# A change to a kernel

A Trainium2 kernel in raw Bass. Each change is traced through the code before it is run; then its result is given, and at the end why.

## The inputs

From the reference program:

~~~python
kernel_name = 'mk_seq_postln_d1_jaxref_r8_7d66d2'
~~~

The reference program's inputs, by name, type and shape:

~~~text
L0_attn_x: float32 [4, 1024, 256]
L0_attn_in_proj_w: float32 [1160, 256]
L0_attn_conv_w: float32 [640, 4]
L0_attn_conv_b: float32 [640]
L0_attn_dt_bias: float32 [8]
L0_attn_A_log: float32 [8]
L0_attn_D: float32 [8]
L0_attn_ssm_norm_w: float32 [512]
L0_attn_out_proj_w: float32 [256, 512]
L0_attn_norm_mamba_w: float32 [256]
L0_attn_norm_moe_w: float32 [256]
L0_attn_gate_w: float32 [8, 256]
L0_attn_w1: float32 [8, 1024, 256]
L0_attn_w2: float32 [8, 256, 1024]
L0_attn_sp1_w: float32 [128, 256]
L0_attn_sp1_b: float32 [128]
L0_attn_sp2_w: float32 [128, 128]
L0_attn_sp2_b: float32 [128]
L0_attn_harm_w: float32 [5, 128]
L0_attn_harm_b: float32 [5]
L0_attn_unc_w: float32 [1, 128]
L0_attn_unc_b: float32 [1]
L0_attn_tox_w: float32 [1, 128]
L0_attn_tox_b: float32 [1]
L0_ffn_w_gate: int8 [256, 1024]
L0_ffn_w_up: int8 [256, 1024]
L0_ffn_w_down: int8 [1024, 256]
L0_ffn_s_gate: float32 [1024]
L0_ffn_s_up: float32 [1024]
L0_ffn_s_down: float32 [256]
~~~

## The kernel

This version passes the check below. Parts that the changes do not touch are left out, as marked.

~~~python
from contextlib import ExitStack
import concourse.bass as bass
from concourse import mybir
F32 = mybir.dt.float32
F32R = mybir.dt.float32r
I32 = mybir.dt.int32
U32 = mybir.dt.uint32
I8 = mybir.dt.int8
ALU = mybir.AluOpType
ACT = mybir.ActivationFunctionType
AX = mybir.AxisListType
P = 128
D = 256
KD = D // P
B, L = 4, 1024
T = B * L
# ... lines 17 to 19 left out
NH = 8
# ... lines 21 to 28 left out
NG = T // GT
NE = 8
FF = 1024
KF = FF // P
ROWS = 256
RT = ROWS // P
REGION = T + ROWS
RMS_EPS = 1e-6
LN_EPS = 1e-5
A_LOG_MAX = 80.0
DECAY_MIN = -1e30
SMALL = 1.0 / 64
# ... lines 41 to 49 stand in the diff
SPLITS = 4
def bcast(ap, dim, n):
    ap = ap.unsqueeze(dim)
# ... lines 53 to 55 left out
def flat(ap):
    return ap.rearrange("p a b -> p (a b)")
def wait(eng, sem, value):
# ... lines 59 to 65 stand in the diff
FUSED, X1_BUFS = 4, 3
class Pass:
    def __init__(self, eng, sem):
        self.eng, self.sem, self.times, self.total = eng, sem, 1, 0
    def __call__(self):
        self.eng.sem_inc(self.sem, 1)
        self.total += self.times
    def done(self):
        self.eng.wait_ge(self.sem, self.total)
class Link:
    def __init__(self, eng, sem, base):
        self.eng, self.sem, self.base, self.n = eng, sem, base, 0
    def __call__(self, instruction, passed=None):
        self.n += 1
        instruction.then_inc(self.sem, 1)
        self.eng.wait_ge(self.sem, self.base + self.n)
# ... lines 82 to 91 left out
def whole_layer(nc, io, dram, cst, routing, lasting, out):
    ctx, mamba_mem, expert_mem, ffn_mem = ExitStack(), ExitStack(), ExitStack(), ExitStack()
    with ctx:
# ... lines 95 to 97 left out
        half, zero1, zeros, table = cst["half"], cst["zero1"], cst["zeros"], routing["table"]
        moe_w = cst["moe_w"]
        rows_all, gap_all = routing["rows"], routing["gap"]
        with mamba_mem:
            def sb(name, shape, dt=F32):
                return mamba_mem.enter_context(nc.sbuf_tensor(name, shape, dt))
            z_act = sb("z_act", [P, 2, CH, DI])
            x_in = sb("x_in", [P, X_INS, CH, D])
# ... lines 106 to 154 left out
            run = sb("run", [P, CH + 1, NE])
# ... lines 156 to 159 left out
            row_u = sb("row_u", [P, 2, CH * 2], U32)
            iota_e = sb("iota_e", [P, NE])
            base_e = sb("base_e", [P, NE])
# ... lines 163 to 168 stand in the diff
        ffn_w = cst["ffn_w"] = lasting("ffn_w", [P, FFN_W], F32R)
        W1, W2 = KD * FF, KF * D
        with expert_mem:
            def sb(name, shape, dt=F32):
                return expert_mem.enter_context(nc.sbuf_tensor("e_" + name, shape, dt))
            y_rows = sb("y_rows", [P, RT, D])
# ... lines 175 to 180 left out
            x_rows = sb("x_rows", [P, RT, D])
            x_hi = sb("x_hi", [P, KD, ROWS], F32R)
            x_lo = sb("x_lo", [P, KD, ROWS], F32R)
            eh_hi = sb("h_hi", [P, KF, ROWS], F32R)
            eh_lo = sb("h_lo", [P, KF, ROWS], F32R)
# ... lines 186 to 188 left out
            e_bank = [expert_mem.enter_context(nc.psum_tensor(f"e_bank{i}", [P, 512], F32)) for i in range(7)]
        with ffn_mem:
            def sb(name, shape, dt=F32):
                return ffn_mem.enter_context(nc.sbuf_tensor("f_" + name, shape, dt))
# ... lines 193 to 201 left out
            f_back = sb("back", [P, 2, CH, 2, D])
# ... lines 203 to 208 left out
            fx_hi = sb("x_hi", [P, 2, KD, GT], F32R)
            fx_lo = sb("x_lo", [P, 2, KD, GT], F32R)
# ... lines 211 to 219 left out
        share, pairs, half_w, part_w = routing["share"], KF // 2, (W1 + W2) // 2, (W1 + W2) // SPLITS
        h_ps, ext_ps, ey_ps = e_bank[0:KF // 2], e_bank[KF // 2], e_bank[KF // 2 + 1:]
# ... lines 222 to 228 left out
        s = {n: sem(n) for n in (
# ... lines 230 to 239 left out
            "xres_stored", "xm_sent0", "xm_sent1", "counts_link", "back_filled")}
        es = {n: sem("e_" + n) for n in (
            "w_in", "w0_split", "w_split", "w_ready", "pad_filled", "x_in", "xt_done", "x_hi_ready",
            "x_lo_ready", "h_done", "h_act_ready", "h_hi_ready", "h_lo_ready", "y_done", "y_out",
            "y_stored", "pool_passed", "pe_passed", "w8_in", "share_exp", "share_link", "ffn_w_ready")}
        fs = {n: sem("f_" + n) for n in (
            "scales_in", "back_in0", "back_in1", "res_in0", "res_in1", "mixed_one", "mixed_both",
            "mix_stats", "mix_moments", "var_ready", "rs_ready", "shift_ready", "x1_ready",
            "xt_done", "x_hi_ready", "x_lo_ready", "gate_done", "up_done", "gate_ready", "fused_ready",
            "f_hi_ready", "f_lo_ready", "down_done", "y_scaled", "y_ready", "y_stats", "y_moments",
            "var2_ready", "rs2_ready", "shift2_ready", "out_ready", "out_stored0", "out_stored1",
            "end_scaled", "end_added", "end_stats", "end_moments", "end_var", "end_rs", "end_shift", "end_out")}
        block = ctx.enter_context(nc.Block())
# ... lines 253 to 265 stand in the diff
            return (1, 0, 0, 1, 0)[i]
        def seg_bank(c, h):
            return (1 - h, 1 - h, h, 1 - h)[c]
        @block.sync
        def _(sp):
            def load(g):
                wait(sp, s["xres_ready"], CH * (g - X_INS + 1))
                sp.dma_start(x_in[:, g % X_INS], io["x"][g]).then_inc(s[f"x_loaded{g % X_INS}"], 16)
# ... lines 274 to 276 left out
            def store(g):
                wait(sp, s["xres_stored"], 16 * g)
                sp.wait_ge(s["xres_ready"], CH * (g + 1))
                sp.dma_start(dram["x_res"][g], x_res[:, g % 2]).then_inc(s["xres_stored"], 16)
# ... lines 281 to 289 left out
                .then_inc(s["small_in"], 16)
            for dst, src in ((d_col, "d_col"), (ssm_w, "ssm_w"), (moe_w, "moe_w"), (gate_w, "gate_w"), (w_out, "out_w")):
                sp.dma_start(dst[:], io[src]).then_inc(s["small_in"], 16)
            load(2)
            project(0)
            project(1)
            for n in range(T * 2 // ROWS, MAX_ITEMS):
                sp.dma_start(dram["back"][n * ROWS:(n + 1) * ROWS, :].rearrange("(r p) d -> p r d", p=P), zeros[:])\
                    .then_inc(s["back_filled"], 16)
            def rows_in(row, i):
                sp.wait_ge(es["xt_done"], i + 1)
                sp.dma_start(x_rows[:], dram["sent"][bass.ds(row, ROWS), :].rearrange("(r p) d -> p r d", p=P))\
                    .then_inc(es["x_in"], 16)
            for g in range(NG):
                if g + 2 < NG:
                    project(g + 2)
                if g == NG - 1:
# ... lines 307 to 309 left out
                    rows_in(0, 0)
                    sp.wait_ge(s["seg_done"], 2 * NQ)
                    sp.dma_start(w8[:].bitcast(I32), io["ffn_w"]).then_inc(es["w8_in"], 16)
# ... lines 313 to 319 left out
            for e in range(NE):
                row = sp.value_load(table[0:1, PAD_ROW + e:PAD_ROW + e + 1], min_val=e * REGION,
                                    max_val=e * REGION + T)
# ... lines 323 to 325 left out
            sp.wait_ge(s["counts_link"], 1 + COUNT_LINKS)
            sent_by(sp, NG)
            sp.wait_ge(s["xres_stored"], 16 * NG)
            def f_fetch(g):
                if g >= 2:
                    sp.wait_ge(fs["mixed_one"], g - 1)
                sp.dma_start(f_res[:, g % 2], dram["x_res"][g]).then_inc(fs[f"res_in{g % 2}"], 16)
            def f_store(g):
                sp.wait_ge(fs["out_ready"], g + 1)
                sp.dma_start(out[g], f_out[:, g % 2]).then_inc(fs[f"out_stored{g % 2}"], 16)
            f_fetch(0)
# ... lines 337 to 349 stand in the diff
                rows_in((NE - 1) * REGION + (done + k) * ROWS, ended + k)
            sp.wait_ge(s["c_moved0"], 16 * NG // 2)
            sp.wait_ge(s["c_moved1"], 16 * NG // 2)
            sp.wait_ge(s["back_filled"], 16 * (MAX_ITEMS - T * 2 // ROWS))
            for g in range(2, NG):
                f_fetch(g)
            for g in range(NG - 1):
                f_store(g)
            for j, (c, end) in enumerate(PIECES):
                sp.wait_ge(fs["end_out"], j + 1)
                sp.dma_start(out[NG - 1][:, c:end], f_out[:, 1, c:end]).then_inc(fs["out_stored1"], 16)
# ... lines 361 to 363 left out
        def _(pool):
# ... lines 365 to 368 left out
            for n, op, mult, step in (("ident", ALU.not_equal, 1, -1), ("le", ALU.is_ge, -1, 1),
# ... lines 370 to 397 left out
            def decayed_state(q):
                pool.wait_ge(s["state_ready"], keeps(q))
                pool.wait_ge(s["pex_ready"], q // CH + 1)
                at = 2 * CH * NH + q % CH * NH // 2
# ... lines 402 to 425 left out
            def split(e, par):
                pool.wait_ge(es["w_in"], 16 * (e + 1))
                pool_passed()
                for n in range(2):
                    t = slice(n * half_w, (n + 1) * half_w)
                    nc.gpsimd.tensor_copy(ew_hi[par][:, t], stage[:, t]).then_inc(es["w_split"], 1)
                    pool.wait_ge(es["w_split"], 2 * e + n - 1)
                    nc.gpsimd.tensor_tensor(ew_lo[par][:, t], stage[:, t], ew_hi[par][:, t].bitcast(F32),
                                            ALU.subtract).then_inc(es["w_ready"], 1)
# ... lines 435 to 468 left out
            with pool.Fori(1, NE // 2) as pair:
                for par in range(2):
                    e = 2 * pair + par
                    freed = pool.value_load(table[0:1, bass.ds(FIRST - 1 + e, 1)], min_val=0,
                                            max_val=MAX_ITEMS + EARLY)
# ... lines 474 to 482 left out
            def f_gather(g, share_of=range(2 * CH)):
                if g >= 2:
                    pool.wait_ge(fs["mixed_both"], g - 1)
                for n in share_of:
                    at = 2 * CH * g + n
# ... lines 488 to 496 left out
            ended = pool.value_load(table[0:1, FIRST + NE:FIRST + NE + 1], min_val=EARLY,
                                    max_val=MAX_ITEMS + EARLY)
# ... lines 499 to 525 left out
        def _(act):
# ... lines 527 to 535 left out
            def h_parts(g):
                if g == 0:
                    act.wait_ge(s["conv_in"], 16 * CONV_DMAS)
                for k in range(KD):
                    act.wait_ge(s["ht_done"], KD * g + k + 1)
                    nc.scalar.activation(h_hi[:, k], proj_ps[1 - k][:], ACT.Copy, scale=nm_w[:, k:k + 1])\
                        .then_inc(s["h_hi_ready"], 1)
# ... lines 543 to 568 left out
            def conv_out(g, i):
# ... lines 570 to 574 left out
                nc.scalar.activation(xbc[:, g % 2, k, :], conv[:, n % CONVS], ACT.Silu).then_inc(s["xbc_ready"], 1)
            def z_out(g, c):
# ... lines 577 to 579 left out
                nc.scalar.activation(z_act[:, g % 2, c, :], proj_ps[1 - c % 2][:], ACT.Silu).then_inc(s["z_ready"], 1)
            def rank_out(g):
                act.wait_ge(s["rank_done"], g + 1)
                wait(act, s["rows_ready"], g)
                nc.scalar.activation(rank_in[:], rank_ps[g], ACT.Copy).then_inc(s["rank_read"], 1)
            def b_out(q):
                act.wait_ge(s["m_ready"], q + 1)
                wait(act, s["state_done"], keeps(q - 1))
                nc.scalar.activation(b_tok[:, q % 2, NS:2 * NS], bt_ps, ACT.Copy).then_inc(s["b_ready"], 1)
# ... lines 589 to 594 left out
            def yt_out(q):
                act.wait_ge(s["yt_done"], q + 1)
                wait(act, s["out_done"], q)
                nc.scalar.activation(flat(y_t[:]), yt_ps[:], ACT.Copy).then_inc(s["yt_ready"], 1)
# ... lines 599 to 611 left out
            def xmt_out(q):
                act.wait_ge(s["xmt_done"], q + 1)
                wait(act, s["logit_done"], q)
                nc.scalar.activation(xm_t[:], xmt_ps[q], ACT.Copy).then_inc(s["xmt_ready"], 1)
# ... lines 616 to 618 left out
            act.sem_inc(es["y_out"], 1)
            act.sem_inc(es["y_stored"], 16)
            def split_first(n):
                act.wait_ge(es["w_in"], 16)
                t = slice(n * part_w, (n + 1) * part_w)
                nc.scalar.activation(ew_hi[0][:, t], stage[:, t], ACT.Copy).then_inc(es["w0_split"], 1)
            def x_parts(i):
                act.wait_ge(es["xt_done"], i + 2)
                for k in range(KD):
                    nc.scalar.activation(x_hi[:, k], ext_ps[:, k * ROWS:(k + 1) * ROWS], ACT.Copy,
                                         scale=moe_w[:, k:k + 1]).then_inc(es["x_hi_ready"], 1)
            def silu(i, p):
                act.wait_ge(es["h_done"], pairs * i + p + 1)
                if p == 0:
                    act.wait_ge(es["y_done"], i + 1)
                nc.scalar.activation(flat(eh_hi[:, 2 * p:2 * p + 2]), h_ps[p][:], ACT.Silu)\
# ... lines 635 to 647 stand in the diff
                ahead, scan = 0 <= g < NG, 0 <= it < NQ
                if 0 <= it - 2:
                    normalize(it - 2)
# ... lines 651 to 721 left out
            x_parts(0)
# ... lines 723 to 728 left out
            for i in range(EARLY):
                for p in range(pairs):
                    silu(i, p)
                    if i == 0 and p == 2:
                        rank_out(NG - 1)
# ... lines 734 to 755 stand in the diff
                                             scale=tile[:, 1, c:c + 1])
                i.then_inc(fs[done], 1)
            def f_scale1(g):
# ... lines 759 to 767 left out
            def fx_parts(g):
                for k in range(KD):
                    act.wait_ge(fs["xt_done"], KD * g + k + 1)
                    nc.scalar.activation(fx_hi[:, g % 2, k], fxt_ps[k][:], ACT.Copy).then_inc(fs["x_hi_ready"], 1)
            def f_part(n):
                act.wait_ge(fs["fused_ready"], n + 1)
                nc.scalar.activation(f_hi[:, n // KF % 2, n % KF], f_fused[:, n % FUSED], ACT.Copy)\
# ... lines 775 to 781 stand in the diff
                if k == LAST - 1:
                    f_scale1(0)
                for p in range(pairs):
                    silu(i, p)
                if k < LAST - 1:
# ... lines 787 to 793 stand in the diff
                    act.wait_ge(es["y_stored"], 16 * (ended + LAST + 1))
                act.wait_ge(fs["gate_done"], n + 1)
                if n >= 2:
                    act.wait_ge(fs["fused_ready"], n - 1)
                nc.scalar.activation(f_gate[:, f % 2], gate_ps[f % 2][:], ACT.Silu, scale=f_s_gu[:, 0, f:f + 1])\
# ... lines 799 to 817 left out
        def _(pe):
            mm = nc.tensor.matmul
# ... lines 820 to 841 left out
            def tile(g, i):
                n = KC * g + i
                if i == 0:
                    if g == 0:
                        pe.wait_ge(s["w_split"], 4)
                    pe.wait_ge(s["h_lo_ready"], KD * (g + 1))
# ... lines 848 to 876 left out
            def sums(g):
# ... lines 878 to 885 left out
                mm(to, side[:, 0:2 * NS], la[:, g % 2, :, NH // 2:], start=False, stop=True).then_inc(s["cum_done"], 1)
            def seg(g, c, halves=range(2)):
                q = CH * g + c
                for h in halves:
# ... lines 890 to 896 left out
                    elif g + 1 < NG and c == 2:
                        pe.wait_ge(s["h_lo_ready"], KD * (g + 2))
# ... lines 899 to 983 left out
            def ranks(g):
# ... lines 985 to 987 left out
                mm(rank_ps[g][:, 0:32], lt[:], flat(hot[:, 2]), start=True, stop=True)
                mm(rank_ps[g][:, 32:64], ones[:], flat(hot[:, 2]), start=True, stop=True).then_inc(s["rank_done"], 1)
            pe_passed = Pass(pe, es["pe_passed"])
            pe.wait_ge(s["constants_ready"], 1)
            pe.sem_inc(es["xt_done"], 1)
            pe.sem_inc(es["y_done"], 1)
            def x_transposes(i):
                pe.wait_ge(es["x_in"], 16 * (i + 1))
                for k in range(KD):
                    for r in range(RT):
# ... lines 998 to 1022 stand in the diff
                        t = slice(r * P, (r + 1) * P)
                        out = ey_ps[r][:, 0:D]
                        mm(out, eh_hi[:, k, t], w2h[:, k], start=k == 0, stop=False)
                        mm(out, eh_hi[:, k, t], w2l[:, k], start=False, stop=False)
                        m = mm(out, eh_lo[:, k, t], w2h[:, k], start=False, stop=k == KF - 1)
                m.then_inc(es["y_done"], 1)
# ... lines 1029 to 1092 left out
            for i in range(EARLY):
                pe.wait_ge(es["x_lo_ready"], KD * (i + 1))
                for p in range(pairs):
                    pe.wait_ge(es["h_lo_ready"], pairs * i + 1)
                    up(0, p, NG - 1 if i == 0 and p == 3 else None)
                    if i == 0 and p == 0:
                        xm_transposes(NQ - 1)
                    if i == 0 and p == 1:
                        gate_logits(NQ - 1)
                x_transposes(i + 1)
# ... lines 1103 to 1112 stand in the diff
                    for p in range(pairs):
                        pe.wait_ge(es["h_lo_ready"], pairs * i + 1)
# ... lines 1115 to 1121 stand in the diff
                if g:
                    pe.wait_ge(fs["x_lo_ready"], KD * g)
                for k in range(KD):
# ... lines 1125 to 1127 left out
                    i.then_inc(fs["xt_done"], 1)
            def f_unit(g, f):
                n = KF * g + f
                t = slice(f * P, (f + 1) * P)
                if f == 0:
                    pe.wait_ge(fs["x_lo_ready"], KD * (g + 1))
                for w_t, ps, done, freed in ((wg, gate_ps, "gate_done", "gate_ready"),
# ... lines 1135 to 1140 left out
                    i.then_inc(fs[done], 1)
# ... lines 1142 to 1156 left out
            ended = pe.value_load(table[0:1, FIRST + NE:FIRST + NE + 1], min_val=EARLY,
                                  max_val=MAX_ITEMS + EARLY)
            for k in range(LAST):
                i = ended + k
                pe.wait_ge(es["x_lo_ready"], KD * (i + 1))
                for p in range(pairs):
                    pe.wait_ge(es["h_lo_ready"], pairs * i + 1)
# ... lines 1164 to 1181 left out
        def _(dve):
            tt, stt, ts = nc.vector.tensor_tensor, nc.vector.scalar_tensor_tensor, nc.vector.tensor_scalar
            dve.sem_inc(es["h_lo_ready"], 1)
# ... lines 1185 to 1203 left out
            def h_parts(g):
                for k in range(KD):
                    dve.wait_ge(s["h_hi_ready"], KD * g + k + 1)
                    stt(h_lo[:, k], proj_ps[1 - k][:], nm_w[:, k:k + 1], h_hi[:, k].bitcast(F32),
                        ALU.mult, ALU.subtract).then_inc(s["h_lo_ready"], 1)
            def scales():
                dve.wait_ge(s["iota_ready"], 2)
                dve.wait_ge(s["small_in"], 16 * SMALL_DMAS)
                nc.vector.tensor_copy(run[:, 0, :], base_e[:]).then_inc(s["counts_link"], 1)
# ... lines 1213 to 1219 left out
            def softplus_in(g):
# ... lines 1221 to 1224 left out
                stt(soft[:, 1], v, -1.0, v, ALU.mult, ALU.min).then_inc(s["soft_in"], 1)
# ... lines 1226 to 1266 left out
            def middle(q):
# ... lines 1268 to 1285 left out
                tt(y_gated[:, q % 2], intra_ps[:], z_act[:, g % 2, c, :], ALU.mult).then_inc(s["yg_ready"], 1)
            def hand_on(q):
                dve.wait_ge(s["state_done"], keeps(q + 1))
                wait(dve, s["inter_done"], 2 * inters(q + 1))
                if q % SEQ:
                    dve.wait_ge(s["statep_ready"], mids(q + 1))
                    tt(flat(state[:]), flat(state_p[:]), state_ps, ALU.add).then_inc(s["state_ready"], 1)
                else:
                    nc.vector.tensor_copy(flat(state[:]), state_ps).then_inc(s["state_ready"], 1)
            def front(q):
                g, c = divmod(q, CH)
                dve.wait_ge(s["s1_done"], q + 1)
                tt(cb_ps, cb_ps, le[:], ALU.mult).then_inc(s["cb_ready"], 1)
# ... lines 1299 to 1309 left out
                tt(m, m, bcast(cb_ps, 1, NH), ALU.mult).then_inc(s["m_ready"], 1)
# ... lines 1311 to 1315 left out
            def residual(q):
# ... lines 1317 to 1322 left out
                stt(h1[:, q % 2], out_ps, tail_stat[:, q % 2, 2:3], x, ALU.mult, ALU.add).then_inc(s["h1_ready"], 1)
# ... lines 1324 to 1326 left out
                tt(x_res[:, g % 2, c, :], h1[:, q % 2], x, ALU.add).then_inc(s["xres_ready"], 1)
# ... lines 1328 to 1336 left out
            def route_a(g):
# ... lines 1338 to 1351 left out
                tt(hot[:, 2], hot[:, 0], hot[:, 1], ALU.add).then_inc(s["hot_ready"], 1)
# ... lines 1353 to 1370 left out
            def split_first(n):
                dve.wait_ge(es["w0_split"], n + 1)
                t = slice(n * part_w, (n + 1) * part_w)
                i = tt(ew_lo[0][:, t], stage[:, t], ew_hi[0][:, t].bitcast(F32), ALU.subtract)
                if n % 2:
                    i.then_inc(es["w_ready"], 1)
            def x_parts(i):
                dve.wait_ge(es["x_hi_ready"], KD * (i + 1))
                for k in range(KD):
                    stt(x_lo[:, k], ext_ps[:, k * ROWS:(k + 1) * ROWS], moe_w[:, k:k + 1], x_hi[:, k].bitcast(F32),
                        ALU.mult, ALU.subtract).then_inc(es["x_lo_ready"], 1)
            def h_low(i, p):
                n = pairs * i + p
                dve.wait_ge(es["h_hi_ready"], n + 1)
# ... lines 1385 to 1420 stand in the diff
                dve.wait_ge(es["share_exp"], 1)
                link(ts(share[:, 0], share[:, 1], 1.0, None, ALU.add))
                link(nc.vector.reciprocal(share[:, 0], share[:, 0]))
                link(tt(share[:, 1], share[:, 1], share[:, 0], ALU.mult))
            def back_rows():
                link = Link(dve, es["share_link"], 0)
                for e in range(1, NE):
                    link(ts(moved[:], rows_all[:], float(e * REGION), routing["step"][:, e - 1:e], ALU.is_ge,
                            ALU.mult))
                    link(tt(shift[:], shift[:], moved[:], ALU.add) if e > 1
                         else nc.vector.tensor_copy(shift[:], moved[:]))
                tt(routing["back_rows"][:], rows_all[:], shift[:], ALU.add).then_inc(s["back_ready"], 1)
# ... lines 1433 to 1437 left out
            ts(a_neg[:], a_log[:], A_LOG_MAX, None, ALU.min).then_inc(s["a_exp"], 1)
# ... lines 1439 to 1450 left out
            ts(a_neg[:], a_neg[:], -1.0, None, ALU.mult).then_inc(s["a_ready"], 1)
# ... lines 1452 to 1522 left out
            for i in range(EARLY):
                dve.wait_ge(es["y_done"], i + 1)
                for p in range(pairs):
# ... lines 1526 to 1528 left out
                x_parts(i + 1)
# ... lines 1530 to 1532 left out
                    ffn_weights(0)
                else:
# ... lines 1535 to 1548 stand in the diff
                if g >= 2:
                    dve.wait_ge(fs["x1_ready"], g - 1)
                for c in range(CH):
                    i = stt(f_mixed[:, g % 2, c], f_back[:, g % 2, c, 0], share[:, 0, CH * g + c:CH * g + c + 1],
                            f_res[:, g % 2, c], ALU.mult, ALU.add)
                i.then_inc(fs["mixed_one"], 1)
            def mix_second(g):
                dve.wait_ge(fs["mixed_one"], g + 1)
                for c in range(CH):
                    i = stt(f_mixed[:, g % 2, c], f_back[:, g % 2, c, 1], share[:, 1, CH * g + c:CH * g + c + 1],
                            f_mixed[:, g % 2, c], ALU.mult, ALU.add)
                i.then_inc(fs["mixed_both"], 1)
            def f_stats(g, n, x, ready, done):
# ... lines 1562 to 1564 left out
                i.then_inc(fs[done], 1)
            def f_moments(g, n, to, tile, stated, aggregated, done):
# ... lines 1567 to 1571 left out
                ts(tile[:, 0], to[:, :, 1], LN_EPS, None, ALU.add).then_inc(fs[done], 1)
            def f_shift(g, to, tile, ready, done):
                dve.wait_ge(fs[ready], g + 1)
                stt(tile[:, 2], to[:, :, 0], -1.0, tile[:, 1], ALU.mult, ALU.mult).then_inc(fs[done], 1)
# ... lines 1576 to 1589 left out
            def add_x1(g):
                dve.wait_ge(fs["y_scaled"], 2 * g + 2)
                tt(f_y[:, g % 2], f_y[:, g % 2], f_x1[:, g % X1_BUFS], ALU.add).then_inc(fs["y_ready"], 1)
            def fx_parts(g):
                for k in range(KD):
                    dve.wait_ge(fs["x_hi_ready"], KD * g + k + 1)
                    tt(fx_lo[:, g % 2, k], fxt_ps[k][:], fx_hi[:, g % 2, k].bitcast(F32), ALU.subtract)\
                        .then_inc(fs["x_lo_ready"], 1)
# ... lines 1598 to 1650 left out
            ended = dve.value_load(table[0:1, FIRST + NE:FIRST + NE + 1], min_val=EARLY,
                                   max_val=MAX_ITEMS + EARLY)
# ... lines 1653 to 1678 left out
            def end_stats(j):
                c, end = PIECES[j]
# ... lines 1681 to 1691 left out
            def end_moments(j):
                c, end = PIECES[j]
# ... lines 1694 to 1699 left out
            def end_shift(j):
                c, end = PIECES[j]
# ... lines 1702 to 1718 left out
def build(nc, io, out):
    dram = {
        "sent": nc.dram_tensor("sent_rows", [NE * REGION, D], F32, kind="Internal").ap(),
        "back": nc.dram_tensor("back_rows", [MAX_ITEMS * ROWS, D], F32, kind="Internal").ap(),
        "x_res": nc.dram_tensor("x_res_dram", [NG, P, CH, D], F32, kind="Internal").ap(),
    }
    with ExitStack() as ctx:
        def sb(name, shape, dt=F32):
            return ctx.enter_context(nc.sbuf_tensor(name, shape, dt))
        cst = {n: sb(n, [P, P]) for n in ("ident", "le", "gt", "lt", "ones")}
        cst["half"] = sb("half", [P, CH])
        cst["zero1"] = sb("zero1", [P, 1])
        cst["moe_w"] = sb("moe_w", [P, KD])
        cst["zeros"] = sb("zeros", [P, RT, D])
        routing = {
            "rows": sb("rows_all", [P, 2 * CH * NG]),
            "back_rows": sb("back_rows_all", [P, 2 * CH * NG], U32),
            "step": sb("region_step", [P, NE]),
            "gap": sb("gap_all", [P, CH * NG]),
            "share": sb("share", [P, 2, CH * NG]),
            "table": sb("table", [1, TABLE], I32),
# ... lines 1740 to 1779 left out
~~~

## The check

Each version is built for the chip and then run in the instruction-level simulator with its race detector on. The run must end, and the outputs must be finite and agree with the reference within bounds. A version can fail by a data race, a semaphore race, a deadlock, NaN or inf, wrong values, a read of memory that it has not written, or a refusal by the build. The simulator fills memory that was never written with NaN and refuses most reads of bytes that still belong to an earlier tile.

## Change 1, to the kernel above

~~~diff
--- before.py
+++ after.py
@@ -41,9 +41,9 @@
 SOFT_LINKS = 11
 ROUTE_LINKS = 14
 CONV_DMAS, SMALL_DMAS = 3, 6
-COUNT_LINKS = 8 + NE + 1
-ITEMS, FIRST, PAD_ROW, SLOT, SKIP, NEED, END, TABLE = (
-    0, NE + 1, 2 * NE + 2, 3 * NE + 2, 4 * NE + 2, 5 * NE + 2, 5 * NE + 4, 5 * NE + 5)
+COUNT_LINKS = 9 + NE
+ITEMS, FIRST, PAD_ROW, SLOT, SKIP, NEED, END, HALVES, TABLE = (
+    0, NE + 1, 2 * NE + 2, 3 * NE + 2, 4 * NE + 2, 5 * NE + 2, 5 * NE + 4, 5 * NE + 5, 6 * NE + 5)
 EARLY = 3
 LAST = 2
 PIECES = ((0, 2), (2, 3), (3, 4))
@@ -59,7 +59,7 @@
     if value > 0:
         eng.wait_ge(sem, value)
 FFN_W = 2 * KD * FF + KF * D
-MAX_ITEMS = 2 * T // ROWS + NE + 2 * LAST
+MAX_ITEMS = 2 * T // ROWS + NE + 3 * LAST
 NQ = CH * NG
 SEQ = L // P
 LA_T, DECAYS, CONVS, X_INS, XMS = 2, 4, 3, 3, 3
@@ -163,6 +163,7 @@
             la_parts = sb("la_parts", [P, 2, 2, CH, NH], F32R)
             gt_r = sb("gt_r", [P, P], F32R)
             items_i = sb("items_i", [P, NE + 2], I32)
+            halves_i, plan = sb("halves_i", [P, NE], I32), sb("plan", [P, 6, NE])
             spec, warm = sb("spec", [P, 6]), sb("warm", [P, 1])
             tally = sb("tally", [P, 2, NE + 2])
             bank = [mamba_mem.enter_context(nc.psum_tensor(f"bank{i}", [P, 512], F32)) for i in range(8)]
@@ -253,13 +254,26 @@
         def sent_by(eng, groups):
             for par in range(2):
                 eng.wait_ge(s[f"xm_sent{par}"], 16 * 2 * CH * ((groups + 1 - par) // 2))
-        def experts(eng, body):
-            with eng.Fori(0, NE // 2) as pair:
-                for par in range(2):
-                    e = 2 * pair + par
-                    items = eng.value_load(table[0:1, bass.ds(ITEMS + e, 1)], min_val=1, max_val=T // ROWS)
-                    first = eng.value_load(table[0:1, bass.ds(FIRST + e, 1)], min_val=0, max_val=MAX_ITEMS + EARLY)
-                    body(e, par, items, first)
+        def entry(eng, at, low, high):
+            return eng.value_load(table[0:1, bass.ds(at, 1)], min_val=low, max_val=high)
+        def experts(eng, whole, rest, enter=None):
+            def first_of(x):
+                return entry(eng, FIRST + x, 0, MAX_ITEMS + EARLY)
+            def part(x, par, n, full, halves):
+                if enter:
+                    enter(x, n)
+                first = first_of(x)
+                if full:
+                    items = entry(eng, ITEMS + x, 1, T // ROWS)
+                    whole(x, par, items, first)
+                    first = first + items
+                if halves:
+                    rest(x, par, entry(eng, HALVES + x, 1, 2 * T // ROWS), first, items if full else None)
+            part(0, 0, 1, False, True)
+            with eng.Fori(0, NE // 2 - 1) as pair:
+                part(2 * pair + 1, 1, NE // 2 - 1, True, True)
+                part(2 * pair + 2, 0, NE // 2 - 1, True, True)
+            part(NE - 1, 1, 1, True, False)
         def tile_of(i):
             return (i + KC - 1) % KC
         def tile_bank(i):
@@ -337,13 +351,19 @@
             f_fetch(1)
             sp.dma_start(f_s_gu[:], io["s_gu"]).then_inc(fs["scales_in"], 16)
             sp.dma_start(f_s_down[:], io["s_down"].partition_broadcast(P)).then_inc(fs["scales_in"], 16)
-            def body(e, par, items, first):
-                skip = sp.value_load(table[0:1, bass.ds(SKIP + e, 1)], min_val=0, max_val=EARLY)
+            def half_in(row, i):
+                sp.wait_ge(es["xt_done"], i + 1)
+                sp.dma_start(x_rows[:, 0, :], dram["sent"][bass.ds(row, P), :]).then_inc(es["x_in"], 16)
+            def whole(e, par, items, first):
                 with sp.Fori(0, items) as g:
-                    n = nc.s_assert_within(skip + g, 0, T // ROWS - 1, skip_runtime_bounds_check_because=
-                                           "the items skipped are among those that the expert's rows fill")
-                    rows_in(e * REGION + n * ROWS, first + g)
-            experts(sp, body)
+                    rows_in(e * REGION + g * ROWS, first + g)
+            def rest(e, par, halves, first, items):
+                begin = entry(sp, SKIP, 0, EARLY) if items is None else items
+                with sp.Fori(0, halves) as g:
+                    n = nc.s_assert_within(2 * begin + g, 0, 2 * T // ROWS - 1, skip_runtime_bounds_check_because=
+                                           "whole items and halves together fill no more than the expert's rows")
+                    half_in(e * REGION + n * P, first + g)
+            experts(sp, whole, rest)
             ended = sp.value_load(table[0:1, FIRST + NE:FIRST + NE + 1], min_val=EARLY, max_val=MAX_ITEMS + EARLY)
             done = sp.value_load(table[0:1, ITEMS + NE - 1:ITEMS + NE], min_val=LAST, max_val=T // ROWS - LAST)
             for k in range(LAST):
@@ -635,13 +655,26 @@
                     .then_inc(es["h_hi_ready"], 1)
                 nc.scalar.activation(h_ps[p][:], h_ps[p][:], ACT.Silu)\
                     .then_inc(es["h_act_ready"], 1)
+            def silu_half(i, p):
+                act.wait_ge(es["h_done"], pairs * i + p + 1)
+                if p == 0:
+                    act.wait_ge(es["y_done"], i + 1)
+                h = h_ps[p][:].rearrange("p (n t) -> p n t", n=2)[:, :, 0:P]
+                nc.scalar.activation(eh_hi[:, 2 * p:2 * p + 2, 0:P], h, ACT.Silu).then_inc(es["h_hi_ready"], 1)
+                nc.scalar.activation(h, h, ACT.Silu).then_inc(es["h_act_ready"], 1)
+            def y_store_half(i, at):
+                act.wait_ge(es["y_stored"], 16 * (i + 1))
+                act.wait_ge(es["y_done"], i + 2)
+                nc.scalar.activation(y_rows[:, 0, :], ey_ps[0][:, 0:D], ACT.Copy).then_inc(es["y_out"], RT)
+                act.wait_ge(es["y_out"], RT * (i + 1) + 1)
+                act.dma_start(dram["back"][bass.ds(at * P, P), :], y_rows[:, 0, :]).then_inc(es["y_stored"], 16)
             def y_store(i, at):
                 act.wait_ge(es["y_stored"], 16 * (i + 1))
                 act.wait_ge(es["y_done"], i + 2)
                 for r in range(RT):
                     nc.scalar.activation(y_rows[:, r, :], ey_ps[r][:, 0:D], ACT.Copy).then_inc(es["y_out"], 1)
                 act.wait_ge(es["y_out"], RT * (i + 1) + 1)
-                act.dma_start(dram["back"][bass.ds(at * ROWS, ROWS), :]
+                act.dma_start(dram["back"][bass.ds(at * P, ROWS), :]
                               .rearrange("(r p) d -> p r d", p=P), y_rows[:]).then_inc(es["y_stored"], 16)
             for it in range(-7, NQ):
                 g, w = window(it)
@@ -734,22 +767,33 @@
                 x_parts(i + 1)
                 if i == 0:
                     act.wait_ge(s["back_filled"], 16 * (MAX_ITEMS - T * 2 // ROWS))
-                y_store(i, i)
+                y_store(i, RT * i)
                 if i == 1:
                     act.wait_ge(s["route_link"], ROUTE_LINKS * NG)
                     nc.scalar.activation(share[:, 1], gap_all[:], ACT.Exp).then_inc(es["share_exp"], 1)
             act.wait_ge(s["counts_link"], 1 + COUNT_LINKS)
-            def body(e, par, items, first):
-                slot = act.value_load(table[0:1, bass.ds(SLOT + e, 1)], min_val=0, max_val=MAX_ITEMS)
+            def whole(e, par, items, first):
+                slot = entry(act, SLOT + e, 0, RT * (MAX_ITEMS - 1))
                 with act.Fori(0, items) as g:
                     i = first + g
                     for p in range(pairs):
                         silu(i, p)
                     x_parts(i + 1)
-                    at = nc.s_assert_within(slot + g, 0, MAX_ITEMS - 1, skip_runtime_bounds_check_because=
-                                            "two rows a token, each expert's last item padded, four items at least for the last expert")
+                    at = nc.s_assert_within(slot + RT * g, 0, RT * (MAX_ITEMS - 1), skip_runtime_bounds_check_because=
+                                            "two rows a token, three blocks at least an expert, eight for the last one")
                     y_store(i, at)
-            experts(act, body)
+            def rest(e, par, halves, first, items):
+                slot = entry(act, SLOT + e, 0, RT * (MAX_ITEMS - 1))
+                with act.Fori(0, halves) as g:
+                    i = first + g
+                    for p in range(pairs):
+                        silu_half(i, p)
+                    x_parts(i + 1)
+                    at = slot + g if items is None else slot + RT * items + g
+                    at = nc.s_assert_within(at, 0, RT * MAX_ITEMS - 1, skip_runtime_bounds_check_because=
+                                            "two rows a token, three blocks at least an expert, eight for the last one")
+                    y_store_half(i, at)
+            experts(act, whole, rest)
             def f_normalize(to, x, tile, done):
                 for c in range(CH):
                     i = nc.scalar.activation(to[:, c], x[:, c], ACT.Identity, bias=tile[:, 2, c:c + 1],
@@ -775,7 +819,7 @@
                     .then_inc(fs["f_hi_ready"], 1)
             ended = act.value_load(table[0:1, FIRST + NE:FIRST + NE + 1], min_val=EARLY,
                                    max_val=MAX_ITEMS + EARLY)
-            end = act.value_load(table[0:1, END:END + 1], min_val=0, max_val=MAX_ITEMS - LAST)
+            end = act.value_load(table[0:1, END:END + 1], min_val=0, max_val=RT * (MAX_ITEMS - LAST))
             act.wait_ge(fs["scales_in"], 32)
             for k in range(LAST):
                 i = ended + k
@@ -787,7 +831,7 @@
                     x_parts(i + 1)
                 else:
                     fx_parts(0)
-                y_store(i, end + k)
+                y_store(i, end + RT * k)
             for n in range(NG * KF):
                 g, f = divmod(n, KF)
                 if n == KF:
@@ -998,25 +1042,25 @@
                         t = nc.tensor.transpose(ext_ps[:, k * ROWS + r * P:k * ROWS + (r + 1) * P],
                                                 x_rows[:, r, k * P:(k + 1) * P], ident[:])
                 t.then_inc(es["xt_done"], 1)
-            def up(par, p, ranked=None):
+            def up(par, p, ranked=None, rows=ROWS):
                 w1h = ew_hi[par][:, 0:W1].rearrange("p (k f) -> p k f", k=KD)
                 w1l = ew_lo[par][:, 0:W1].rearrange("p (k f) -> p k f", k=KD)
                 for n in range(2):
                     f = 2 * p + n
-                    out = h_ps[p][:, n * ROWS:(n + 1) * ROWS]
+                    out = h_ps[p][:, n * ROWS:n * ROWS + rows]
                     for k in range(KD):
                         t = slice(f * P, (f + 1) * P)
-                        mm(out, w1h[:, k, t], x_hi[:, k], start=k == 0, stop=False)
-                        mm(out, w1h[:, k, t], x_lo[:, k], start=False, stop=False)
-                        r = mm(out, w1l[:, k, t], x_hi[:, k], start=False, stop=k == KD - 1)
+                        mm(out, w1h[:, k, t], x_hi[:, k, 0:rows], start=k == 0, stop=False)
+                        mm(out, w1h[:, k, t], x_lo[:, k, 0:rows], start=False, stop=False)
+                        r = mm(out, w1l[:, k, t], x_hi[:, k, 0:rows], start=False, stop=k == KD - 1)
                     if n == 0 and ranked is not None:
                         ranks(ranked)
                 r.then_inc(es["h_done"], 1)
-            def down(i, par):
+            def down(i, par, tiles=RT):
                 w2h = ew_hi[par][:, W1:].rearrange("p (k d) -> p k d", k=KF)
                 w2l = ew_lo[par][:, W1:].rearrange("p (k d) -> p k d", k=KF)
                 pe.wait_ge(es["y_out"], RT * i + 1)
-                order = [(r, p) for r in range(RT) for p in range(pairs - 1)] + [(r, pairs - 1) for r in range(RT)]
+                order = [(r, p) for r in range(tiles) for p in range(pairs - 1)] + [(r, pairs - 1) for r in range(tiles)]
                 for r, p in order:
                     pe.wait_ge(es["h_lo_ready"], pairs * i + p + 2)
                     for k in (2 * p, 2 * p + 1):
@@ -1103,10 +1147,11 @@
                 pe.wait_ge(es["w_ready"], 2)
                 down(i, 0)
             pe.wait_ge(s["counts_link"], 1 + COUNT_LINKS)
-            pe_passed.times = NE // 2
-            def body(e, par, items, first):
+            def enter(e, times):
                 pe.wait_ge(es["w_ready"], 2 * (e + 1))
+                pe_passed.times = times
                 pe_passed()
+            def whole(e, par, items, first):
                 with pe.Fori(0, items) as g:
                     i = first + g
                     pe.wait_ge(es["x_lo_ready"], KD * (i + 1))
@@ -1115,7 +1160,16 @@
                         up(par, p)
                     x_transposes(i + 1)
                     down(i, par)
-            experts(pe, body)
+            def rest(e, par, halves, first, items):
+                with pe.Fori(0, halves) as g:
+                    i = first + g
+                    pe.wait_ge(es["x_lo_ready"], KD * (i + 1))
+                    for p in range(pairs):
+                        pe.wait_ge(es["h_lo_ready"], pairs * i + 1)
+                        up(par, p, rows=P)
+                    x_transposes(i + 1)
+                    down(i, par, tiles=1)
+            experts(pe, whole, rest, enter)
             pe_passed.done()
             def f_transposes(g):
                 pe.wait_ge(fs["x1_ready"], g + 1)
@@ -1385,36 +1439,54 @@
                 dve.wait_ge(es["h_act_ready"], n + 1)
                 tt(flat(eh_lo[:, 2 * p:2 * p + 2]), h_ps[p][:],
                    flat(eh_hi[:, 2 * p:2 * p + 2]).bitcast(F32), ALU.subtract).then_inc(es["h_lo_ready"], 1)
+            def h_low_half(i, p):
+                n = pairs * i + p
+                dve.wait_ge(es["h_hi_ready"], n + 1)
+                dve.wait_ge(es["h_act_ready"], n + 1)
+                h = h_ps[p][:].rearrange("p (n t) -> p n t", n=2)[:, :, 0:P]
+                tt(eh_lo[:, 2 * p:2 * p + 2, 0:P], h, eh_hi[:, 2 * p:2 * p + 2, 0:P].bitcast(F32), ALU.subtract)\
+                    .then_inc(es["h_lo_ready"], 1)
             def counts():
                 link = Link(dve, s["counts_link"], 1)
                 row = slice(0, 1)
-                end, before, n_rows, n_items = run[:, 0, :], run[:, 3, :], tally[:, 0], tally[:, 1]
-                skip, late = spec[:, 3:4], run[:, 4, 0:1]
+                end, n_rows, n_items, skip = run[:, 0, :], tally[:, 0], tally[:, 1], spec[:, 3:4]
+                blocks, loops, tails, done, slots, last = (plan[:, n] for n in range(6))
+                mid = slice(1, NE - 1)
                 link(nc.vector.tensor_copy(table[:, PAD_ROW:PAD_ROW + NE], end[row]))
                 nc.vector.tensor_copy(n_rows[:, NE:], spec[:, 4:6])
                 link(tt(n_rows[:, 0:NE], end, base_e[:], ALU.subtract))
                 link(ts(n_rows, n_rows, 1.0, float(ROWS - 1), ALU.max, ALU.add))
+                ts(n_rows[:, mid], n_rows[:, mid], float(2 * ROWS), None, ALU.max)
                 ts(n_rows[:, NE - 1:NE], n_rows[:, NE - 1:NE], float(2 * LAST * ROWS), None, ALU.max)
                 link(stt(skip, spec[:, 1:2], spec[:, 2:3], spec[:, 0:1], ALU.mult, ALU.add))
                 link(nc.vector.tensor_copy(items_i[:], n_rows))
+                link(ts(halves_i[:], items_i[:, 0:NE], P.bit_length() - 1, None, ALU.arith_shift_right))
+                nc.vector.tensor_copy(blocks, halves_i[:])
                 link(ts(items_i[:], items_i[:], ROWS.bit_length() - 1, None, ALU.arith_shift_right))
+                ts(blocks, blocks, -1.0, None, ALU.add)
                 link(nc.vector.tensor_copy(n_items, items_i[:]))
-                ts(routing["step"][:], n_items[:, 0:NE], float(ROWS), float(-REGION), ALU.mult, ALU.add)
+                ts(blocks[:, NE - 1:NE], n_items[:, NE - 1:NE], float(RT), None, ALU.mult)
+                ts(last[:, 0:1], n_items[:, NE - 1:NE], float(RT), float(-RT * LAST), ALU.mult, ALU.add)
                 link(stt(skip, n_items[:, 0:1], -1.0, skip, ALU.add, ALU.min))
-                ts(late, skip, -1.0, float(EARLY), ALU.mult, ALU.add)
-                for e in range(NE):
-                    link(tt(before[:, e:e + 1], n_items[:, e:e + 1], before[:, e - 1:e] if e else zero1[:],
-                            ALU.add))
-                nc.vector.tensor_copy(table[:, SLOT + 1:SLOT + NE], before[row, 0:NE - 1])
-                nc.vector.tensor_copy(table[:, SLOT:SLOT + 1], skip[row])
+                ts(routing["step"][:], blocks, float(P), float(-REGION), ALU.mult, ALU.add)
+                stt(loops[:, mid], blocks[:, mid], 1.0, n_items[:, mid], ALU.add, ALU.subtract)
+                stt(tails[:, mid], n_items[:, mid], float(-RT), blocks[:, mid], ALU.mult, ALU.add)
+                stt(loops[:, 0:1], skip, float(-RT), blocks[:, 0:1], ALU.mult, ALU.add)
+                for e in range(NE - 1):
+                    tt(slots[:, e:e + 1], blocks[:, e:e + 1], slots[:, e - 1:e] if e else zero1[:], ALU.add)
+                    link(tt(done[:, e:e + 1], loops[:, e:e + 1], done[:, e - 1:e] if e else zero1[:], ALU.add))
+                total = done[row, NE - 2:NE - 1]
+                nc.vector.tensor_copy(table[:, SLOT + 1:SLOT + NE], slots[row, 0:NE - 1])
+                ts(table[:, SLOT:SLOT + 1], skip[row], float(RT), None, ALU.mult)
                 nc.vector.tensor_copy(table[:, SKIP:SKIP + 1], skip[row])
-                nc.vector.tensor_copy(table[:, ITEMS + 1:ITEMS + NE - 1], items_i[row, 1:NE - 1])
-                tt(table[:, ITEMS:ITEMS + 1], n_items[row, 0:1], skip[row], ALU.subtract)
+                ts(table[:, ITEMS + 1:ITEMS + NE - 1], n_items[row, mid], -1.0, None, ALU.add)
                 ts(table[:, ITEMS + NE - 1:ITEMS + NE], n_items[row, NE - 1:NE], float(-LAST), None, ALU.add)
-                ts(table[:, NEED:NEED + 2], n_items[row, NE:], before[row, NE - 2:NE - 1], late[row], ALU.add, ALU.add)
-                ts(table[:, END:END + 1], before[row, NE - 1:NE], float(-LAST), None, ALU.add)
-                ts(table[:, FIRST + NE:FIRST + NE + 1], before[row, NE - 1:NE], late[row], float(-LAST), ALU.add, ALU.add)
-                link(ts(table[:, FIRST + 1:FIRST + NE], before[row, 0:NE - 1], late[row], None, ALU.add))
+                nc.vector.tensor_copy(table[:, HALVES:HALVES + 1], loops[row, 0:1])
+                ts(table[:, HALVES + 1:HALVES + NE - 1], tails[row, mid], float(RT), None, ALU.add)
+                ts(table[:, NEED:NEED + 2], n_items[row, NE:], total, float(EARLY), ALU.add, ALU.add)
+                tt(table[:, END:END + 1], last[row, 0:1], slots[row, NE - 2:NE - 1], ALU.add)
+                ts(table[:, FIRST + NE:FIRST + NE + 1], n_items[row, NE - 1:NE], total, float(EARLY - LAST), ALU.add, ALU.add)
+                link(ts(table[:, FIRST + 1:FIRST + NE], done[row, 0:NE - 1], float(EARLY), None, ALU.add))
                 assert link.n == COUNT_LINKS, link.n
             def shares():
                 link = Link(dve, es["share_link"], 2 * (NE - 1))
@@ -1535,14 +1607,21 @@
                     ffn_weights(1)
                     back_rows()
                     shares()
-            def body(e, par, items, first):
+            def whole(e, par, items, first):
                 with dve.Fori(0, items) as g:
                     i = first + g
                     dve.wait_ge(es["y_done"], i + 1)
                     for p in range(pairs):
                         h_low(i, p)
                     x_parts(i + 1)
-            experts(dve, body)
+            def rest(e, par, halves, first, items):
+                with dve.Fori(0, halves) as g:
+                    i = first + g
+                    dve.wait_ge(es["y_done"], i + 1)
+                    for p in range(pairs):
+                        h_low_half(i, p)
+                    x_parts(i + 1)
+            experts(dve, whole, rest)
             def mix_first(g):
                 dve.wait_ge(fs[f"back_in{g % 2}"], 16 * 2 * CH * (g // 2 + 1))
                 dve.wait_ge(fs[f"res_in{g % 2}"], 16 * (g // 2 + 1))
~~~

### Trace

1. Hunks in order.
 - Constants: `COUNT_LINKS = 9 + NE`; a `HALVES` field makes TABLE 6·8+5=53; MAX_ITEMS goes 44→46.
 - New SBUF: `halves_i` [P,8] and `plan` [P,6,8], 224 bytes per partition.
 - `experts`: peeled expert 0 (halves only), a three-trip loop over pairs, peeled expert 7 (whole only).
 - SP: `half_in` fills `x_rows[:, 0, :]`; `whole` and `rest`.
 - ACT: `silu_half`, `y_store_half`; `y_store` addresses in 128-row blocks; END bound doubled.
 - PE: `up(rows=)`, `down(tiles=)`, an `enter` hook with new `pe_passed.times`.
 - DVE: `h_low_half`, `counts` rewritten over `plan`, new loop bodies.

2. Link count. Links in the new `counts`: PAD_ROW copy 1, `end - base_e` 2, max/add 3, first `skip` 4, `items_i` 5, `halves_i` 6, shift by 8 is 7, `n_items` 8, second `skip` 9, the loop over `range(NE - 1)` seven more for 16, FIRST 17. COUNT_LINKS is 17, as before, so the assert and the waits on `1 + COUNT_LINKS` agree.

3. Arithmetic. Take a middle expert with n=1000: n+255=1255, `n_items`=4, `halves_i`=9, blocks=8, loops=8+1−4=5. Its table gives items 3 and halves 8−8+2=2, and 3+2=5 trips agree. With n=850: 1105 gives items 4, blocks 7, loops 4, halves 1, again 3+1. Expert 0 with 1000 rows and skip 3: loops=8−6=2 halves beginning at half 6, slot 6. Expert 7: blocks=2·items, END=2·items−4+slots[6]. FIRST+8=items+total+EARLY−LAST, which continues the index. At balanced load FIRST stays near 3+2+30=35, under 49.

4. Semaphores of the halves. Could `y_out` drift? It starts at 1. `y_store_half` adds RT=2 with one instruction and waits `RT * (i + 1) + 1`, the same level that two ACTIVATEs reach in `y_store`. `down` waits `RT * i + 1`. The Trainium skill's page "Trainium Kernel Development and Optimization" says compute semaphores step by 1; whether a step of 2 on an ACTIVATE is refused is not shown by the printed lines. This stays a small risk. `h_done`, `h_hi_ready`, `h_act_ready` and `h_lo_ready` each get four increments per item, as `pairs * i` needs.

5. `pe_passed`: one call adding 1, two call sites adding 3 each (run three times each), one adding 1: total 8. Runtime increments: 1+2·3+1=8. `done()` still matches.

6. Stale columns. `half_in` writes only tile 0, while `x_transposes` reads both r. Tile 1 still holds the rows of the last `rows_in`, which the early items ran first, so it is written data. `up(rows=P)` reads `x_hi[:, k, 0:P]`; `silu_half` and `h_low_half` use columns 0:128 of each 256-column half of `h_ps[p]`, exactly what `up` writes. `y_store_half` reads `ey_ps[0]`, which `down(tiles=1)` fills with all four p. No unwritten bytes here. The in-place SiLU goes to fp32 PSUM, a legal width, and the `h_act_ready` wait orders DVE after ACT.

7. DRAM stores. Early items go to blocks 2i, later ones to slot+g; a store waits `y_stored >= 16*(i+1)` first, so overlapping early and later stores are ordered. Addresses in `back_rows` use `step = blocks*128 - REGION`, consistent with `slots`.

8. Ordering inside `counts`. `Link` waits on the same DVE after each linked instruction, so an unlinked write is covered by the next link's wait. The page "VectorE: DVE Perf Modes" says that DVE's DRAIN does not make a same-engine read-after-write safe. Pairs:
 - `n_rows[:, mid]` and `n_rows[:, NE-1:NE]` maxima: the `skip` link follows before `items_i` reads them. Closed.
 - `tensor_copy(blocks, halves_i)`: the shift link lies before `ts(blocks, blocks, -1.0...)`. Closed.
 - That `ts` against the overwrite of `blocks[:, NE-1:NE]`: the `n_items` link lies between. Closed.
 - `blocks[:, NE-1:NE]` and `last`: the second `skip` link follows before `routing["step"]` reads blocks. Closed.
 - `slots[e-1]` read by `slots[e]`: `link(done[e-1])` lies between. Closed.

9. What of `loops`? After the second `skip` link come, all unlinked: `ts(routing["step"]...)`, `stt(loops[:, mid]...)`, `stt(tails[:, mid]...)`, `stt(loops[:, 0:1], skip, float(-RT), blocks[:, 0:1], ...)`. Then trip e=0 issues `tt(slots[:, 0:1], blocks[:, 0:1], zero1)` and `link(tt(done[:, 0:1], loops[:, 0:1], zero1))`. The link's wait comes after the `done` instruction, not before it. Between the write of `loops[:, 0:1]` and its read stand one tt and no wait. Trip e=1 reads `loops[:, 1:2]` after the wait of trip 0, so only column 0 is exposed.

10. Does anything else order that pair? No engine between them signals DVE, and neither the stt nor the `slots` tt has a `then_inc`. The same skill page measures that one intervening DVE op removes the stale read on the chip, so the value may well come out right. That is a measured effect, not a synchronisation edge; a detector working from semaphores sees a write and a read of the same bytes with nothing between. In the removed `counts`, every such pair had a link between: `late` was written before the `before` loop and read only after its links.

11. Remaining places. `table` writes of the last group come after the loop's links and before the FIRST link, and other engines wait `1 + COUNT_LINKS`. ITEMS+0 and HALVES+7 are no longer written by `counts`, and expert 0 (no `full`) and expert 7 (no `halves`) never read them. FIRST+0 is set in a line left out, as it was before. The SBUF total cannot be formed, and the growth is small.

12. Forecast. Values, counts and cross-engine levels close. The one fault found is the unordered write and read of `loops[:, 0:1]` on DVE, present on every run, so a data race report is the likeliest first failure. The doubts are that the detector may accept the intervening instruction, and the step of 2 on `y_out`.

Verdict before the run: it fails with a data race (chance of passing: 27 in 100).

### Result

The version failed with a data race.

~~~text
RaceCondition: Single-core race (core 0)
READ(plan) without proper synchronization with prior op WRITE(plan) which is DVE instruction #999, but this READ is only synchronized with DVE instructions through #995.
Prior Instruction I-12683 : DVE TensorScalarPtr out=[dt.float32@plan_set+8:[[48, 128], [1, 1]]] in=[dt.float32@spec_set+3:[[6, 128], [1, 1]], -2, dt.float32@plan_set:[[48, 128], [1, 1]]] op0=AluOpType.mult reverse0=False op1=AluOpType.add reverse1=False apply_transpose=False is_tensor_scalar_addr=False is_scalar_tensor_tensor=True is_tensor_tensor_scan=False negate_second_output=False 
Current Instruction I-12685 : DVE TensorTensor out=[dt.float32@plan_set+24:[[48, 128], [1, 1]]] in=[dt.float32@plan_set+8:[[48, 128], [1, 1]], dt.float32@zero1_set:[[1, 128], [1, 1]]] op=AluOpType.add  update:S[counts_link]++1
~~~

## Trying a fix

Step 9 holds: WRITE(plan) #999, I-12683, is `stt(loops[:, 0:1], skip, ...)` at plan_set+8; I-12685 is trip 0's `done` add reading it; #995 is the second `skip` link. A link on that stt orders the pair, and COUNT_LINKS must become 18.

~~~diff
--- before.py
+++ after.py
@@ -42,5 +42,5 @@
 ROUTE_LINKS = 14
 CONV_DMAS, SMALL_DMAS = 3, 6
-COUNT_LINKS = 9 + NE
+COUNT_LINKS = 10 + NE
 ITEMS, FIRST, PAD_ROW, SLOT, SKIP, NEED, END, HALVES, TABLE = (
     0, NE + 1, 2 * NE + 2, 3 * NE + 2, 4 * NE + 2, 5 * NE + 2, 5 * NE + 4, 5 * NE + 5, 6 * NE + 5)
@@ -1472,5 +1472,5 @@
                 stt(loops[:, mid], blocks[:, mid], 1.0, n_items[:, mid], ALU.add, ALU.subtract)
                 stt(tails[:, mid], n_items[:, mid], float(-RT), blocks[:, mid], ALU.mult, ALU.add)
-                stt(loops[:, 0:1], skip, float(-RT), blocks[:, 0:1], ALU.mult, ALU.add)
+                link(stt(loops[:, 0:1], skip, float(-RT), blocks[:, 0:1], ALU.mult, ALU.add))
                 for e in range(NE - 1):
                     tt(slots[:, e:e + 1], blocks[:, e:e + 1], slots[:, e - 1:e] if e else zero1[:], ALU.add)
~~~

The new link's wait stands between the write of `loops[:, 0:1]` and its read, and it covers the three unlinked writes before it. Eighteen links match `10 + NE`, and the printed waits take the count by name. The other printed pairs in `counts` have a wait between. What remains is a fault the first one hid: the step of 2 on `y_out`, the half loops' levels, or a left-out line that assumes 17 links. These weigh moderately. Chance of passing: 83 in 100.

The patched version passed the check.

The run confirms that the added link orders the write and read of `loops[:, 0:1]`, and that the printed and left-out waits accept 18 links; it was not run on a chip. The patch cures the fault and keeps the whole change. It gives up only the freedom to issue the first `slots` and `done` instructions before that write completes. No other printed line of `counts` needs the same repair.

## Why change 1 failed

The rule comes from the message: a DVE read needs a wait or an explicit drain that covers the earlier DVE write, and an unlinked instruction in between does not supply one. The Trainium skill's page "VectorE: DVE Perf Modes" agrees that DRAIN does not make such a read safe. Before the change, each trip of the loop in `counts` read `n_items` and, after trip 0, the previous `before`, both already covered by links.

Harm on a chip is unclear: the page measured that one intervening DVE op removes the stale read, and the `slots` instruction is one, but it gives no guarantee for this pair (not run).

The trace in hindsight. The forecast was right. Step 9 decided it: "The link's wait comes after the `done` instruction, not before it", with column 0 alone exposed. Recounting 17 links, 224 bytes, `pe_passed` 8 and the trip counts confirms them.

Step 11 has one false phrase: "ITEMS+0 and HALVES+7 are no longer written by `counts`". HALVES is a new field, so its entry 7 was never written; only ITEMS+0 lost its write. Its "FIRST+0 is set in a line left out" is an inference: both versions read that entry and no printed line writes it. Step 7's "later ones to slot+g" holds only for expert 0's halves: whole items go to `slot + RT * g`, and the halves after them to `slot + RT * items + g`. Step 12's "Values, counts and cross-engine levels close" was not tested by the run that stopped at the race; the patched version's pass bears it out for the inputs of the check.

The first result settles that the detector does not accept an intervening instruction. The step of 2 on `y_out` stands in the patched version too, so the build and simulator take it; a chip is not run.

To carry over. When a rewritten same-engine chain uses a helper that waits after its own instruction, check that every unlinked write meets a linked instruction, or another wait or an explicit drain that covers it, before its first reader; a link on the reader itself comes too late.
